# A change to a kernel

A Trainium2 kernel in raw Bass. Each change is traced through the code before it is run; then its result is given, and at the end why.

## The inputs

The reference program's inputs, by name, type and shape:

~~~text
x: float32 [12500, 128]
src: int32 [212500]
dst: int32 [212500]
edge_attr_128: float32 [212500, 128]
edge_weight: float32 [212500]
L0_gnn_eps: float32 []
L0_gnn_W1: float32 [128, 128]
L0_gnn_b1: float32 [128]
L0_gnn_W2: float32 [128, 128]
L0_gnn_b2: float32 [128]
L1_gnn_W1: float32 [128, 128]
L1_gnn_b1: float32 [128]
L1_gnn_W2: float32 [128, 128]
L1_gnn_b2: float32 [128]
L1_gnn_W3: float32 [128, 128]
L1_gnn_b3: float32 [128]
~~~

## The kernel

This version passes the check below.

~~~python
from contextlib import ExitStack
import numpy as np
import concourse.bass as bass
from concourse import mybir
F32 = mybir.dt.float32
BF16 = mybir.dt.bfloat16
I32 = mybir.dt.int32
ALU = mybir.AluOpType
ACT = mybir.ActivationFunctionType
AX_X = mybir.AxisListType.X
P = 128
T = 4
B = P * T
UNROLL = 4
LN2 = float(np.log(2.0))
LN_EPS = 1e-5
EXP_CAP = 2.0 ** 60
Z_CAP = 40.0
GAMMA = 128.0
ONSET, CUTOFF = 0.8, 1.0
EXP_LN_TABLES = 6
def fills(b, slot, ring, per):
    return per // ring * (b - slot) + per
def wait(engine, semaphore, count):
    if not isinstance(count, int) or count > 0:
        engine.wait_ge(semaphore, count)
def landed(n, slot, ring, per=16):
    return per * len(range(slot, n, ring))
def pipeline(engine, n, tail, step):
    head, whole = 2 * UNROLL, n - n % UNROLL
    for s in range(min(head, whole)):
        step(s, s % UNROLL)
    if head < whole:
        with engine.Fori(head // UNROLL, whole // UNROLL) as turn:
            for u in range(UNROLL):
                step(turn * UNROLL + u, u)
    for s in range(whole, n + tail):
        step(s, s % UNROLL)
def program(nc, x_rows, x_cols, src_t, dst_t, prev_t, next_t, dst_rows, base, dist_t, dist_rows,
            edge, mu, ident_in, iota_in, eps, W01, b01, W02, b02, W11, b11, W12, b12, W13, b13, out):
    NG = x_rows.shape[0]
    NB = edge.shape[0]
    NN = NG * B
    AW = NN + P + 1
    NC = NB * T
    CH = NC // T
    assert NB % UNROLL == 0 and CH <= B
    h0_dram = nc.dram_tensor("h0", (NN, P), F32, kind="Internal").ap()
    h1_dram = nc.dram_tensor("h1", (NN, P), F32, kind="Internal").ap()
    x1_dram = nc.dram_tensor("x1_cols", (NG, P, B), F32, kind="Internal").ap()
    filt_dram = nc.dram_tensor("filtered_edges", (NB, P, B), F32, kind="Internal").ap()
    with ExitStack() as ctx:
        def sb(name, shape, dt=F32):
            return ctx.enter_context(nc.sbuf_tensor(name, shape, dt))
        def sem(name):
            return ctx.enter_context(nc.semaphore(name))
        def sems(name, n):
            return [sem(f"{name}{i}") for i in range(n)]
        bank = [ctx.enter_context(nc.psum_tensor(f"bank{i}", [P, B], F32)) for i in range(8)]
        ident = sb("ident", [P, P])
        iota = sb("iota", [P, P])
        ones = sb("ones", [P, P])
        ones_bf = sb("ones_bf", [P, P], BF16)
        minus_bf = sb("minus_bf", [P, P], BF16)
        neg_mu = sb("neg_mu", [P, 1])
        one_eps = sb("one_eps", [P, 1])
        half_pi = sb("half_pi", [P, 1])
        ln_eps = sb("ln_eps", [P, 1])
        w01, w02, w11, w12, w13 = (sb(n, [P, P]) for n in ("w01", "w02", "w11", "w12", "w13"))
        c01, c02, c11, c12, c13 = (sb(n, [P, 1]) for n in ("c01", "c02", "c11", "c12", "c13"))
        c11m, c12m, c13m = (sb(n, [P, 1]) for n in ("c11m", "c12m", "c13m"))
        place = sb("place", [P, NB, T])
        end_place = sb("end_place", [P, NB, T])
        cut_start = sb("cut_start", [P, NC])
        cut_rest = sb("cut_rest", [P, NC])
        code = sb("code", [1, NB], I32)
        acc = sb("acc", [P, AW])
        ga = [sb(f"gathered{i}", [P, B]) for i in range(4)]
        eb = [sb(f"edges{i}", [P, B]) for i in range(4)]
        mb = [sb(f"message{i}", [P, B]) for i in range(2)]
        hot = [sb(f"hot{i}", [P, B]) for i in range(2)]
        spread = [sb(f"spread{i}", [P, B]) for i in range(4)]
        bf = [sb(f"basis{i}", [P, B]) for i in range(2)]
        pair = [sb(f"logs{i}", [P, 2 * B]) for i in range(2)]
        y1, y2 = [t[:, 0:B] for t in pair], [t[:, B:2 * B] for t in pair]
        a1 = [sb(f"hidden{i}", [P, B]) for i in range(2)]
        fo = [sb(f"filtered{i}", [P, B]) for i in range(2)]
        rest_rows, start_rows = mb, [sb(f"start_rows{i}", [P, B]) for i in range(2)]
        rest = bf + y1
        by_node = y1 + y2
        scan, scan_rows = fo, [sb(f"scan_rows{i}", [P, B]) for i in range(2)]
        src_i = sb("src_i", [P, NC + 4 * T], I32)
        idx = [sb(f"idx{i}", [P, T], I32) for i in range(4)]
        stats = [sb(f"stats{i}", [P, T, 6]) for i in range(2)]
        mv = [sb(f"mean_var{i}", [P, T, 2]) for i in range(4)]
        rstd = [sb(f"rstd{i}", [P, T]) for i in range(4)]
        newton = [sb(f"newton{i}", [P, T]) for i in range(4)]
        shift = [sb(f"shift{i}", [P, T]) for i in range(4)]
        dst_i = sb("dst_i", [P, NC], I32)
        prev_i = sb("prev_i", [P, NC], I32)
        next_i = sb("next_i", [P, NC], I32)
        dist_e = sb("dist_e", [P, NC])
        base_i = sb("base_i", [P, NB], I32)
        good = sb("good", [P, NB])
        first_in = sem("first_in")
        const_in = sem("const_in")
        src_in = sem("src_in")
        ends_set = sem("ends_set")
        setup_v = sem("setup_v")
        clamped = sem("clamped")
        cos_done = sem("cos_done")
        bad_ready = sem("bad_ready")
        bad_sum = sem("bad_sum")
        bad_read = sem("bad_read")
        bias_ready = sem("bias_ready")
        codes_ready = sem("codes_ready")
        cuts_ready = sem("cuts_ready")
        xa_in, xb_in, xc_in = sems("xa_in", 4), sems("xb_in", 4), sems("xc_in", 4)
        a_mv, a_rstd, a_shift, a_norm, a_turned, a_acc, a_log, a_newton = (sem("a_" + n) for n in (
            "mv", "rstd", "shift", "norm", "turned", "acc", "log", "newton"))
        b_hid, b_relu, b_mlp, b_x1, b_turned, b_mv, b_rstd, b_shift, b_norm, b_log, b_newton = (
            sem("b_" + n) for n in (
                "hid", "relu", "mlp", "x1", "turned", "mv", "rstd", "shift", "norm", "log", "newton"))
        c_z, c_cap, c_exp, c_log, c_ssp, c_sum = (sem("c_" + n) for n in (
            "z", "cap", "exp", "log", "ssp", "sum"))
        h0_out, h1_out = (sems(n, 2) for n in ("h0_out", "h1_out"))
        x1_out, out_out = (sems(n, 4) for n in ("x1_out", "out_out"))
        acc_ones = sem("acc_ones")
        gathers_due, edge_loops = sem("gathers_due"), sem("edge_loops")
        idx0_set, idx1_set, e_in = sem("idx0_set"), sem("idx1_set"), sems("e_in", 4)
        dist_in, g0_in, filt_out = sems("dist_in", 4), sems("g0_in", 4), sems("filt_out", 2)
        added, hot0, relu0, turned0, win0, acc0 = (sem(n) for n in (
            "added", "hot0", "relu0", "turned0", "win0", "acc0"))
        squared, basis = sem("squared"), sem("basis")
        z1_done, z2_done, exp_pair, cap_pair, log_pair, ssp1, ssp2 = (sem(n) for n in (
            "z1_done", "z2_done", "exp_pair", "cap_pair", "log_pair", "ssp1", "ssp2"))
        e_turned, filtered = sem("e_turned"), sem("filtered")
        f_in, g1_in = (sems(n, 4) for n in ("f_in", "g1_in"))
        masked, h_turned, start_done, rest_done, scanned = (sem(n) for n in (
            "masked", "h_turned", "start_done", "rest_done", "scanned"))
        scan_turned, scan_copied, hot1, win1, acc1 = (sem(n) for n in (
            "scan_turned", "scan_copied", "hot1", "win1", "acc1"))
        block = ctx.enter_context(nc.Block())
        first_consts = [(ident[:], ident_in), (one_eps[:], eps)]
        consts = [
            (dist_e[:], dist_t), (iota[:], iota_in), (neg_mu[:], mu),
            (w01[:], W01), (w02[:], W02), (w11[:], W11), (w12[:], W12), (w13[:], W13),
            (c01[:], b01), (c02[:], b02), (c11[:], b11), (c12[:], b12), (c13[:], b13),
            (dst_i[:], dst_t), (prev_i[:], prev_t), (next_i[:], next_t),
            (base_i[:], base),
        ]
        FIRST, CONSTS = 16 * len(first_consts), 16 * len(consts)
        def rows(tile):
            return tile[:].rearrange("p (t f) -> p t f", t=T)
        node_row, cap_column = bank[7][:, 0:P], bank[7][:, P:P + 1]
        def one_hot(engine, tile, places):
            return engine.tensor_tensor(rows(tile), node_row.unsqueeze(1).to_broadcast([P, T, P]),
                                        places.rearrange("p a t -> p (a t)").unsqueeze(2).to_broadcast([P, T, P]), ALU.is_equal)
        def in_edge_order(tile):
            return tile[:].rearrange("f (p t) -> f t p", t=T)
        def live(s, lag, n):
            return not isinstance(s, int) or 0 <= s - lag < n
        def logs(s, lag, k):
            first = 0 if live(s, lag, NB) else B
            last = 2 * B if live(s, lag + 2, NB) else B
            return pair[k][:, first:last]
        @block.sync
        def _(sp):
            def norm_x(s, u):
                if isinstance(s, int) and s == 1:
                    for tile, dram in first_consts:
                        sp.dma_start(tile, dram).then_inc(first_in, 16)
                if live(s, 0, NG):
                    wait(sp, a_norm, s - 3)
                    sp.dma_start(ga[u][:], x_rows[bass.ds(s, 1)].rearrange("a p c -> (a p) c")).then_inc(xa_in[u], 16)
                if live(s, 3, NG):
                    j, k = s - 3, (u - 3) % 2
                    wait(sp, a_norm, j + 1)
                    sp.dma_start(h0_dram[bass.ds(j * B, B), :].rearrange("(p t) f -> p (t f)", t=T),
                                 mb[k][:]).then_inc(h0_out[k], 16)
            pipeline(sp, NG, 3, norm_x)
            def edges_0(s, u):
                if live(s, 1, NB):
                    b, r = s - 1, (u - 1) % 4
                    wait(sp, squared, b - 3)
                    sp.dma_start(spread[r][:], dist_rows[bass.ds(b, 1)].rearrange("a c -> (a c)").partition_broadcast(P)).then_inc(dist_in[r], 16)
                if live(s, 2, NB):
                    b, r = s - 2, (u - 2) % 4
                    wait(sp, added, b - 3)
                    wait(sp, e_turned, b - 3)
                    sp.dma_start(eb[r][:], edge[bass.ds(b, 1)].rearrange("a p c -> (a p) c")).then_inc(e_in[r], 16)
                if live(s, 6, NB):
                    b, k = s - 6, u % 2
                    wait(sp, filtered, b + 1)
                    sp.dma_start(filt_dram[bass.ds(b, 1)].rearrange("a p c -> (a p) c"), fo[k][:]).then_inc(filt_out[k], 16)
            pipeline(sp, NB, 6, edges_0)
            def mlp_0(s, u):
                if live(s, 0, NG):
                    wait(sp, b_x1, s - 3)
                    sp.dma_start(eb[u][:], x_cols[bass.ds(s, 1)].rearrange("a p c -> (a p) c")).then_inc(xb_in[u], 16)
                if live(s, 4, NG):
                    j = s - 4
                    wait(sp, b_x1, j + 1)
                    sp.dma_start(x1_dram[bass.ds(j, 1)].rearrange("a p c -> (a p) c"), by_node[u][:]).then_inc(x1_out[u], 16)
                if live(s, 7, NG):
                    j, k = s - 7, (u - 7) % 2
                    wait(sp, b_norm, j + 1)
                    sp.dma_start(h1_dram[bass.ds(j * B, B), :].rearrange("(p t) f -> p (t f)", t=T),
                                 mb[k][:]).then_inc(h1_out[k], 16)
            sp.wait_ge(e_turned, NB)
            pipeline(sp, NG, 7, mlp_0)
            for k in range(2):
                sp.wait_ge(filt_out[k], 16 * NB // 2)
            def edges_1(s, u):
                if live(s, 0, NB):
                    r = u
                    wait(sp, rest_done, s - 3)
                    sp.dma_start(eb[r][:], filt_dram[bass.ds(s, 1)].rearrange("a p c -> (a p) c")).then_inc(f_in[r], 16)
            sp.wait_ge(b_x1, NG)
            pipeline(sp, NB, 0, edges_1)
            def last(s, u):
                if live(s, 0, NG):
                    wait(sp, c_sum, s - 3)
                    sp.dma_start(eb[u][:], x1_dram[bass.ds(s, 1)].rearrange("a p c -> (a p) c")).then_inc(xc_in[u], 16)
                if live(s, 2, NG):
                    j, r = s - 2, (u - 2) % 4
                    wait(sp, c_sum, j + 1)
                    sp.dma_start(out[bass.ds(j, 1)].rearrange("a p c -> (a p) c"), ga[r][:]).then_inc(out_out[r], 16)
            sp.wait_ge(rest_done, NB)
            for r in range(4):
                sp.wait_ge(x1_out[r], landed(NG, r, 4))
            pipeline(sp, NG, 2, last)
            for k in range(2):
                sp.wait_ge(h0_out[k], landed(NG, k, 2))
                sp.wait_ge(h1_out[k], landed(NG, k, 2))
            for r in range(4):
                sp.wait_ge(out_out[r], landed(NG, r, 4))
        @block.gpsimd
        def _(pool):
            def gather_0(s, u):
                wait(pool, idx0_set, s + 1)
                wait(pool, added, s - 3)
                pool.sem_inc(gathers_due, 1)
                for t in range(T):
                    pool.indirect_dma_start(
                        out=ga[u][:, t * P:(t + 1) * P], out_offset=None, in_=h0_dram,
                        in_offset=bass.IndirectOffsetOnAxis(ap=idx[u][:, t:t + 1], axis=0)).then_inc(g0_in[u], 16)
            pool.dma_start(src_i[:], src_t).then_inc(src_in, 16)
            for tile, dram in consts:
                pool.dma_start(tile, dram).then_inc(const_in, 16)
            pool.wait_ge(a_norm, NG)
            for k in range(2):
                pool.wait_ge(h0_out[k], landed(NG, k, 2))
            pipeline(pool, NB, 0, gather_0)
            def gather_1(s, u):
                wait(pool, idx1_set, s + 1)
                wait(pool, masked, s - 3)
                pool.sem_inc(gathers_due, 1)
                for t in range(T):
                    pool.indirect_dma_start(
                        out=ga[u][:, t * P:(t + 1) * P], out_offset=None, in_=h1_dram,
                        in_offset=bass.IndirectOffsetOnAxis(ap=idx[u][:, t:t + 1], axis=0)).then_inc(g1_in[u], 16)
            for g in range(NG):
                pool.wait_ge(b_hid, g + 1)
                nc.gpsimd.memset(acc[:, g * B + 1:(g + 1) * B + 1], 1.0).then_inc(acc_ones, 1)
            for k in range(2):
                pool.wait_ge(h1_out[k], landed(NG, k, 2))
            pipeline(pool, NB, 0, gather_1)
            def add_x1(s, u):
                wait(pool, c_ssp, s + 1)
                wait(pool, xc_in[u], fills(s, u, 4, 16))
                wait(pool, out_out[u], fills(s, u, 4, 16) - 16)
                nc.gpsimd.tensor_tensor(ga[u][:], by_node[u][:], eb[u][:], ALU.add).then_inc(c_sum, 1)
            pool.wait_ge(masked, NB)
            pipeline(pool, NG, 0, add_x1)
        @block.scalar
        def _(act):
            def exp_ln_tables():
                act.add_instruction(mybir.InstLoadActFuncSet(
                    name=nc.get_next_instruction_name(), engine=mybir.EngineType.Activation,
                    act_func_set_id=EXP_LN_TABLES))
            exp_ln_tables()
            act.wait_ge(ends_set, 1)
            def near_rstd(r, log_done, rstd_done, j):
                nc.scalar.activation(rstd[r][:], mv[r][:, :, 1], ACT.Ln, bias=ln_eps[:]).then_inc(log_done, 1)
                wait(act, log_done, j + 1)
                nc.scalar.activation(rstd[r][:], rstd[r][:], ACT.Exp, scale=-0.5).then_inc(rstd_done, 1)
            def norm(k, r, group):
                for t in range(T):
                    last = nc.scalar.activation(mb[k][:, t * P:(t + 1) * P], group[:, t * P:(t + 1) * P], ACT.Relu,
                                                bias=shift[r][:, t:t + 1], scale=rstd[r][:, t:t + 1])
                return last
            def norm_a(s, u):
                if live(s, 2, NG):
                    j, k = s - 2, u % 2
                    wait(act, a_shift, j + 1)
                    wait(act, h0_out[k], fills(j, k, 2, 16) - 16)
                    wait(act, a_turned, j - 1)
                    norm(k, (u - 2) % 4, ga[(u - 2) % 4]).then_inc(a_norm, 1)
                if live(s, 0, NG):
                    wait(act, a_mv, s + 1)
                    near_rstd(u, a_log, a_rstd, s)
            pipeline(act, NG, 2, norm_a)
            def edges_0(s, u):
                if live(s, 2, NB + 2):
                    wait(act, cap_pair, s - 1)
                    z = logs(s, 2, u % 2)
                    nc.scalar.activation(z, z, ACT.Ln, bias=0.5, scale=0.5).then_inc(log_pair, 1)
                if live(s, 2, NB):
                    b, k = s - 2, u % 2
                    wait(act, added, b + 1)
                    nc.scalar.activation(mb[k][:], mb[k][:], ACT.Relu).then_inc(relu0, 1)
                if live(s, 0, NB):
                    k = u % 2
                    wait(act, dist_in[u], fills(s, u, 4, 16))
                    wait(act, z1_done, s - 1)
                    nc.scalar.activation(bf[k][:], spread[u][:], ACT.Square, bias=neg_mu[:]).then_inc(squared, 1)
                if live(s, 1, NB):
                    b, k = s - 1, (u - 1) % 2
                    wait(act, z1_done, b + 1)
                    wait(act, ssp1, b - 1)
                    done = nc.scalar.activation(y1[k][:], bank[k][:], ACT.Exp, bias=c11[:])
                    if not live(s, 3, NB):
                        done.then_inc(exp_pair, 1)
                if live(s, 3, NB):
                    b, k = s - 3, (u - 3) % 2
                    wait(act, z2_done, b + 1)
                    wait(act, ssp2, b - 1)
                    nc.scalar.activation(y2[k][:], bank[2 + k][:], ACT.Exp, bias=c12[:]).then_inc(exp_pair, 1)
                if live(s, 0, NB):
                    k = u % 2
                    wait(act, squared, s + 1)
                    nc.scalar.activation(bf[k][:], bf[k][:], ACT.Exp, scale=-GAMMA).then_inc(basis, 1)
            act.wait_ge(bias_ready, 1)
            act.wait_ge(a_turned, NG)
            for k in range(2):
                act.wait_ge(h0_out[k], landed(NG, k, 2))
            pipeline(act, NB, 4, edges_0)
            def mlp_0(s, u):
                if live(s, 0, NG):
                    wait(act, b_hid, s + 1)
                    wait(act, b_mlp, s - 1)
                    nc.scalar.activation(bf[u % 2][:], bank[u % 2][:], ACT.Relu, bias=c01[:]).then_inc(b_relu, 1)
                if live(s, 4, NG):
                    j, k = s - 4, u % 2
                    wait(act, b_shift, j + 1)
                    wait(act, h1_out[k], fills(j, k, 2, 16) - 16)
                    norm(k, u, bank[4 + u]).then_inc(b_norm, 1)
                if live(s, 2, NG):
                    j, r = s - 2, (u - 2) % 4
                    wait(act, b_mv, j + 1)
                    near_rstd(r, b_log, b_rstd, j)
            act.wait_ge(win0, NB)
            pipeline(act, NG, 4, mlp_0)
            act.wait_ge(clamped, 1)
            nc.scalar.activation(cut_rest[:], cut_rest[:], ACT.Sin, bias=half_pi[:], scale=-float(np.pi)).then_inc(cos_done, 1)
            exp_ln_tables()
            def edges_1(s, u):
                if live(s, 3, NB):
                    b, k = s - 3, (u - 3) % 2
                    wait(act, scan_turned, b + 1)
                    wait(act, win1, b - 1)
                    nc.scalar.activation(scan_rows[k][:], bank[4 + k][:], ACT.Copy).then_inc(scan_copied, 1)
                if live(s, 0, NB):
                    k = u % 2
                    wait(act, g1_in[u], fills(s, u, 4, 64))
                    wait(act, h_turned, s - 1)
                    for t in range(T):
                        act.wait_ge(cuts_ready, 1)
                        nc.scalar.activation(start_rows[k][:, t * P:(t + 1) * P], ga[u][:, t * P:(t + 1) * P], ACT.Copy,
                                             scale=cut_start[:, bass.ds(s * T + t, 1)])
                        last = nc.scalar.activation(rest_rows[k][:, t * P:(t + 1) * P], ga[u][:, t * P:(t + 1) * P], ACT.Copy,
                                                    scale=cut_rest[:, bass.ds(s * T + t, 1)])
                    last.then_inc(masked, 1)
            act.wait_ge(b_norm, NG)
            for k in range(2):
                act.wait_ge(h1_out[k], landed(NG, k, 2))
            pipeline(act, NB, 3, edges_1)
            def last(s, u):
                wait(act, c_cap, s + 1)
                nc.scalar.activation(by_node[u][:], by_node[u][:], ACT.Exp).then_inc(c_exp, 1)
                wait(act, c_exp, s + 1)
                nc.scalar.activation(by_node[u][:], by_node[u][:], ACT.Ln, bias=0.5, scale=0.5).then_inc(c_log, 1)
            pipeline(act, NG, 0, last)
        @block.tensor
        def _(pe):
            def turn(out_bank, tile_of):
                for t in range(T):
                    last = nc.tensor.transpose(out_bank[:, t * P:(t + 1) * P], tile_of(t), ident[:])
                return last
            def turn_a(s, u):
                k = u % 2
                wait(pe, a_norm, s + 1)
                wait(pe, a_acc, s - 3)
                turn(bank[u], lambda t: mb[k][:, t * P:(t + 1) * P]).then_inc(a_turned, 1)
            pe.wait_ge(first_in, FIRST)
            pipeline(pe, NG, 0, turn_a)
            pe.wait_ge(bad_ready, 1)
            bad = cut_start
            for c in range(T):
                last = nc.tensor.matmul(bank[4 + c][:, 0:CH], ones[:], bad[:, c * CH:(c + 1) * CH],
                                        start=True, stop=True)
            last.then_inc(bad_sum, 1)
            def edges_0(s, u):
                if live(s, 1, NB):
                    b, k = s - 1, (u - 1) % 2
                    wait(pe, basis, b + 1)
                    wait(pe, ssp1, b - 1)
                    nc.tensor.matmul(bank[k][:], w11[:], bf[k][:], start=True, stop=True).then_inc(z1_done, 1)
                if live(s, 3, NB):
                    b, k = s - 3, (u - 3) % 2
                    wait(pe, ssp1, b + 1)
                    wait(pe, ssp2, b - 1)
                    nc.tensor.matmul(bank[2 + k][:], w12[:], a1[k][:], start=True, stop=True).then_inc(z2_done, 1)
                if live(s, 4, NB):
                    b, r = s - 4, u % 4
                    wait(pe, e_in[r], fills(b, r, 4, 16))
                    wait(pe, filtered, b)
                    turn(bank[4], lambda t: eb[r][:, t * P:(t + 1) * P]).then_inc(e_turned, 1)
                if live(s, 2, NB):
                    b, k = s - 2, u % 2
                    wait(pe, relu0, b + 1)
                    wait(pe, acc0, b)
                    turn(bank[5], lambda t: mb[k][:, t * P:(t + 1) * P])
                    wait(pe, hot0, b + 1)
                    for t in range(T):
                        last = nc.tensor.matmul(bank[6][:, k * P:(k + 1) * P], mb[k][:, t * P:(t + 1) * P],
                                                hot[k][:, t * P:(t + 1) * P], start=(t == 0), stop=(t == T - 1))
                    last.then_inc(win0, 1)
            pe.wait_ge(bad_read, 1)
            pe.wait_ge(a_acc, NG)
            pipeline(pe, NB, 4, edges_0)
            def mlp_0(s, u):
                if live(s, 0, NG):
                    k = u % 2
                    wait(pe, b_relu, s - 1)
                    nc.tensor.matmul(bank[k][:], w01[:], acc[:, bass.ds(s * B + 1, B)], start=True, stop=True).then_inc(b_hid, 1)
                if live(s, 1, NG):
                    j, k = s - 1, (u - 1) % 2
                    wait(pe, b_relu, j + 1)
                    wait(pe, b_x1, j - 1)
                    nc.tensor.matmul(bank[2 + k][:], w02[:], bf[k][:], start=True, stop=True).then_inc(b_mlp, 1)
                if live(s, 2, NG):
                    j, r = s - 2, (u - 2) % 4
                    wait(pe, b_x1, j + 1)
                    wait(pe, b_norm, j - 3)
                    turn(bank[4 + r], lambda t: in_edge_order(by_node[r])[:, t, :]).then_inc(b_turned, 1)
            pe.wait_ge(acc0, NB)
            pe.wait_ge(ssp2, NB)
            pipeline(pe, NG, 2, mlp_0)
            def edges_1(s, u):
                if live(s, 1, NB):
                    b, k = s - 1, (u - 1) % 2
                    wait(pe, masked, b + 1)
                    wait(pe, scanned, b - 1)
                    turn(bank[k], lambda t: start_rows[k][:, t * P:(t + 1) * P])
                    turn(bank[2 + k], lambda t: rest_rows[k][:, t * P:(t + 1) * P]).then_inc(h_turned, 1)
                if live(s, 2, NB):
                    b, k = s - 2, u % 2
                    wait(pe, scanned, b + 1)
                    wait(pe, scan_copied, b - 1)
                    turn(bank[4 + k], lambda t: scan[k][:, t * P:(t + 1) * P]).then_inc(scan_turned, 1)
                if live(s, 3, NB):
                    b, k = s - 3, (u - 3) % 2
                    window = bank[6][:, 0:P]
                    wait(pe, hot1, b + 1)
                    wait(pe, acc1, b)
                    nc.tensor.matmul(window, ones_bf[0:1, :], ones_bf[0:1, :], start=True, stop=False)
                    halves = hot[k][:].bitcast(BF16).rearrange("p (t w two) -> p t w two", t=T, two=2)
                    for t in range(T):
                        nc.tensor.matmul(window, minus_bf[:], halves[:, t, :, 1], start=False, stop=False)
                    wait(pe, scan_copied, b + 1)
                    for t in range(T):
                        last = nc.tensor.matmul(window, scan_rows[k][:, t * P:(t + 1) * P],
                                                hot[k][:, t * P:(t + 1) * P], start=False, stop=(t == T - 1))
                    last.then_inc(win1, 1)
            pe.wait_ge(b_norm, NG)
            pipeline(pe, NB, 3, edges_1)
            def last_product(s, u):
                wait(pe, c_ssp, s - 3)
                nc.tensor.matmul(bank[u][:], w13[:], acc[:, bass.ds(s * B + 1, B)], start=True, stop=True).then_inc(c_z, 1)
            pe.wait_ge(acc1, NB)
            pipeline(pe, NG, 0, last_product)
        @block.vector
        def _(dve):
            steps = [0]
            def link(ins):
                steps[0] += 1
                ins.then_inc(setup_v, 1)
                dve.wait_ge(setup_v, steps[0])
            V = nc.vector
            V.memset(half_pi[:], float(np.pi / 2))
            V.memset(ln_eps[:], LN_EPS)
            V.memset(ones[:], 1.0)
            V.memset(ones_bf[:], 1.0)
            V.memset(minus_bf[:], -1.0)
            V.memset(acc[:, 0:1], 0.0)
            V.memset(acc[:, NN + 1:AW], 0.0).then_inc(ends_set, 1)
            dve.wait_ge(first_in, FIRST)
            V.tensor_scalar(one_eps[:], one_eps[:], 1.0, None, ALU.add)
            def moments(j, k, r, group, mv_done, old_j, old_r, newton_done, shift_done):
                q, y = newton[old_r][:], rstd[old_r][:]
                for t in range(T):
                    if live(j, 0, NG):
                        V.bn_stats(stats[k][:, t, :], group[:, t * P:(t + 1) * P])
                    if live(old_j, 0, NG):
                        if t == 0:
                            V.scalar_tensor_tensor(q, mv[old_r][:, :, 1], LN_EPS, y, ALU.add, ALU.mult).then_inc(newton_done, 1)
                        else:
                            wait(dve, newton_done, old_j * 4 + t)
                        if t == 1:
                            V.tensor_tensor(q, q, y, ALU.mult).then_inc(newton_done, 1)
                        if t == 2:
                            V.tensor_scalar(q, q, -0.5, 1.5, ALU.mult, ALU.add).then_inc(newton_done, 1)
                        if t == 3:
                            V.tensor_tensor(y, y, q, ALU.mult).then_inc(newton_done, 1)
                if live(j, 0, NG):
                    dve.drain()
                    for t in range(T):
                        last = V.bn_aggr(mv[r][:, t, :], stats[k][:, t, :])
                    last.then_inc(mv_done, 1)
                if live(old_j, 0, NG):
                    wait(dve, newton_done, old_j * 4 + 4)
                    V.scalar_tensor_tensor(shift[old_r][:], mv[old_r][:, :, 0], -1.0, y, ALU.mult, ALU.mult).then_inc(shift_done, 1)
            def norm_a(s, u):
                if live(s, 4, NG):
                    j = s - 4
                    wait(dve, a_turned, j + 1)
                    V.tensor_scalar(acc[:, bass.ds(j * B + 1, B)].rearrange("f (p t) -> f t p", t=T),
                                    rows(bank[u]), one_eps[:], None, ALU.mult).then_inc(a_acc, 1)
                if live(s, 0, NG):
                    wait(dve, xa_in[u], fills(s, u, 4, 16))
                    wait(dve, a_norm, s - 3)
                if live(s, 1, NG):
                    wait(dve, a_rstd, s)
                moments(s, u % 2, u, ga[u], a_mv, s - 1, (u - 1) % 4, a_newton, a_shift)
            pipeline(dve, NG, 4, norm_a)
            dve.wait_ge(src_in, 16)
            for u in range(4):
                V.tensor_copy(idx[u][:], src_i[:, u * T:(u + 1) * T]).then_inc(idx0_set, 1)
            dve.wait_ge(const_in, CONSTS)
            V.tensor_scalar(neg_mu[:], neg_mu[:], -1.0, None, ALU.mult)
            V.tensor_scalar(c11m[:], c11[:], -LN2, None, ALU.add)
            V.tensor_scalar(c12m[:], c12[:], -LN2, None, ALU.add)
            V.tensor_scalar(c13m[:], c13[:], -LN2, None, ALU.add).then_inc(bias_ready, 1)
            flat_place, bad, base_e = place[:].rearrange("p b t -> p (b t)"), cut_start[:], base_i[:].unsqueeze(2).to_broadcast([P, NB, T])
            V.tensor_tensor(bad, dst_i[:], prev_i[:], ALU.is_lt)
            link(V.tensor_tensor(place[:], dst_i[:].rearrange("p (b t) -> p b t", t=T), base_e, ALU.subtract))
            link(V.scalar_tensor_tensor(bad, flat_place, 0.0, bad, ALU.is_lt, ALU.add))
            V.scalar_tensor_tensor(bad, flat_place, float(P - 1), bad, ALU.is_gt, ALU.add).then_inc(bad_ready, 1)
            dve.wait_ge(bad_sum, 1)
            per = NB // T
            for c in range(T):
                link(V.tensor_reduce(good[:, c * per:(c + 1) * per],
                                     bank[4 + c][:, 0:CH].rearrange("a (b t) -> a b t", t=T), AX_X, ALU.add))
            V.tensor_scalar(good[:], good[:], 0.5, None, ALU.is_lt).then_inc(bad_read, 1)
            dve.wait_ge(bad_read, 1)
            V.tensor_copy(node_row, iota[:])
            V.memset(cap_column, EXP_CAP)
            V.scalar_tensor_tensor(code[:], base_i[0:1, :], 1.0, good[0:1, :], ALU.add, ALU.mult).then_inc(codes_ready, 1)
            def code_of(b):
                return dve.value_load(code[0:1, bass.ds(b, 1)], min_val=0, max_val=AW - P)
            def into_acc(first, ready, window, one_edge, done):
                with dve.If(first >= 1):
                    ready()
                    window(acc[:, bass.ds(first, P)]).then_inc(done, 1)
                with dve.Else():
                    ready()
                    dve.sem_inc(edge_loops, 1)
                    for t in range(T):
                        with dve.Fori(0, P) as p:
                            one_edge(p, t)
                            dve.drain()
                    dve.drain().then_inc(done, 1)
            def node(b, p, t):
                n = dve.value_load(dst_rows[bass.ds(b, 1), bass.ds(p + t * P, 1)], min_val=0, max_val=NN - 1)
                return acc[:, bass.ds(n + 1, 1)]
            def edges_0(s, u):
                if live(s, 0, NB + 2):
                    wait(dve, exp_pair, s + 1)
                    z = logs(s, 0, u % 2)
                    V.scalar_tensor_tensor(z, z, EXP_CAP, cap_column.to_broadcast([P, z.shape[1]]), ALU.min, ALU.min).then_inc(cap_pair, 1)
                if live(s, 1, NB):
                    first = code_of(s - 1)
                if live(s, 0, NB):
                    k = u % 2
                    wait(dve, g0_in[u], fills(s, u, 4, 64))
                    V.tensor_copy(idx[u][:], src_i[:, bass.ds(s * T + 4 * T, T)]).then_inc(idx0_set, 1)
                    wait(dve, e_in[u], fills(s, u, 4, 16))
                    V.tensor_tensor(mb[k][:], ga[u][:], eb[u][:], ALU.add).then_inc(added, 1)
                    one_hot(V, hot[k], place[:, bass.ds(s, 1), :]).then_inc(hot0, 1)
                if live(s, 1, NB):
                    b, k = s - 1, (u - 1) % 2
                    def ready():
                        wait(dve, win0, b + 1)
                        wait(dve, acc0, b)
                    def window(columns):
                        return V.tensor_tensor(columns, columns, bank[6][:, k * P:(k + 1) * P], ALU.add)
                    def one_edge(p, t):
                        column = node(b, p, t)
                        V.tensor_tensor(column, column, bank[5][:, bass.ds(p + t * P, 1)], ALU.add)
                    into_acc(first, ready, window, one_edge, acc0)
                if live(s, 0, NB + 2):
                    wait(dve, log_pair, s + 1)
                if live(s, 2, NB):
                    b, k = s - 2, u % 2
                    wait(dve, filt_out[k], fills(b, k, 2, 16) - 16)
                    V.scalar_tensor_tensor(fo[k][:], bank[2 + k][:], c12m[:], y2[k][:], ALU.add, ALU.max).then_inc(ssp2, 1)
                if live(s, 0, NB):
                    k = u % 2
                    V.scalar_tensor_tensor(a1[k][:], bank[k][:], c11m[:], y1[k][:], ALU.add, ALU.max).then_inc(ssp1, 1)
                if live(s, 2, NB):
                    b, k = s - 2, u % 2
                    wait(dve, ssp2, b + 1)
                    wait(dve, e_turned, b + 1)
                    V.tensor_tensor(fo[k][:], fo[k][:], bank[4][:], ALU.mult).then_inc(filtered, 1)
            dve.wait_ge(codes_ready, 1)
            dve.wait_ge(a_acc, NG)
            for k in range(2):
                dve.wait_ge(h0_out[k], landed(NG, k, 2))
            pipeline(dve, NB, 2, edges_0)
            def mlp_0(s, u):
                if live(s, 0, NG):
                    k = u % 2
                    wait(dve, b_mlp, s + 1)
                    wait(dve, xb_in[u], fills(s, u, 4, 16))
                    wait(dve, b_turned, s - 3)
                    wait(dve, x1_out[u], fills(s, u, 4, 16) - 16)
                    V.scalar_tensor_tensor(by_node[u][:], bank[2 + k][:], c02[:], eb[u][:], ALU.add, ALU.add).then_inc(b_x1, 1)
                if live(s, 1, NG):
                    wait(dve, b_turned, s)
                    wait(dve, b_norm, s - 4)
                if live(s, 2, NG):
                    wait(dve, b_rstd, s - 1)
                r = (u - 1) % 4
                moments(s - 1, r % 2, r, bank[4 + r], b_mv, s - 2, (u - 2) % 4, b_newton, b_shift)
            for u in range(4):
                dve.wait_ge(g0_in[u], landed(NB, u, 4, 64))
                V.tensor_copy(idx[u][:], src_i[:, u * T:(u + 1) * T]).then_inc(idx1_set, 1)
            pipeline(dve, NG, 2, mlp_0)
            link(V.tensor_scalar(cut_rest[:], dist_e[:], ONSET, CUTOFF, ALU.max, ALU.min))
            V.tensor_scalar(cut_rest[:], cut_rest[:], -ONSET, 1.0 / (CUTOFF - ONSET), ALU.add, ALU.mult).then_inc(clamped, 1)
            starts, ends, flat_end = prev_i[:].bitcast(F32), next_i[:].bitcast(F32), end_place[:].rearrange("p b t -> p (b t)")
            by_batch = starts.rearrange("p (b t) -> p b t", t=T)
            link(V.tensor_tensor(starts, dst_i[:], prev_i[:], ALU.not_equal))
            V.tensor_tensor(by_batch, by_batch, good[:].unsqueeze(2).to_broadcast([P, NB, T]), ALU.mult)
            V.tensor_tensor(ends, dst_i[:], next_i[:], ALU.not_equal)
            dve.wait_ge(cos_done, 1)
            link(V.tensor_scalar(cut_rest[:], cut_rest[:], 1.0, 0.5, ALU.add, ALU.mult))
            link(V.scalar_tensor_tensor(cut_rest[:], dist_e[:], CUTOFF, cut_rest[:], ALU.is_le, ALU.mult))
            link(V.scalar_tensor_tensor(cut_rest[:], dist_e[:], ONSET, cut_rest[:], ALU.is_lt, ALU.max))
            link(V.tensor_tensor(cut_start[:], cut_rest[:], starts, ALU.mult))
            link(V.tensor_tensor(cut_rest[:], cut_rest[:], cut_start[:], ALU.subtract))
            V.scalar_tensor_tensor(flat_end, place[:].rearrange("p b t -> p (b t)"), 1.0, ends, ALU.add, ALU.mult).then_inc(cuts_ready, 1)
            dve.wait_ge(cuts_ready, 1)
            link(V.tensor_scalar(flat_end, flat_end, -1.0, None, ALU.add))
            def edges_1(s, u):
                if live(s, 4, NB):
                    first = code_of(s - 4)
                if live(s, 0, NB):
                    wait(dve, g1_in[u], fills(s, u, 4, 64))
                    V.tensor_copy(idx[u][:], src_i[:, bass.ds(s * T + 4 * T, T)]).then_inc(idx1_set, 1)
                if live(s, 2, NB):
                    b, k = s - 2, u % 2
                    wait(dve, win1, b - 1)
                    one_hot(V, hot[k], end_place[:, bass.ds(b, 1), :]).then_inc(hot1, 1)
                if live(s, 4, NB):
                    b, k, r = s - 4, u % 2, u % 4
                    def ready():
                        wait(dve, win1, b + 1)
                        wait(dve, acc1, b)
                    def window(columns):
                        return V.tensor_tensor(columns, columns, bank[6][:, 0:P], ALU.mult)
                    def one_edge(p, t):
                        column = node(b, p, t)
                        V.tensor_tensor(column, column, rest[r][:, bass.ds(p + t * P, 1)], ALU.mult)
                    into_acc(first, ready, window, one_edge, acc1)
                if live(s, 1, NB):
                    b, k, r = s - 1, (u - 1) % 2, (u - 1) % 4
                    wait(dve, h_turned, b + 1)
                    wait(dve, f_in[r], fills(b, r, 4, 16))
                    wait(dve, acc1, b - 3)
                    V.tensor_tensor(bank[k][:], bank[k][:], eb[r][:], ALU.mult).then_inc(start_done, 1)
                    V.tensor_tensor(rest[r][:], bank[2 + k][:], eb[r][:], ALU.mult).then_inc(rest_done, 1)
                    wait(dve, rest_done, b + 1)
                    wait(dve, scan_turned, b - 1)
                    V.tensor_tensor_scan(scan[k][:], rest[r][:], bank[k][:], 0.0, ALU.mult, ALU.add).then_inc(scanned, 1)
            dve.wait_ge(b_norm, NG)
            link(V.tensor_copy(node_row, iota[:]))
            dve.wait_ge(acc_ones, NG)
            for r in range(4):
                dve.wait_ge(x1_out[r], landed(NG, r, 4))
            pipeline(dve, NB, 4, edges_1)
            def last_group(s, u):
                if live(s, 0, NG):
                    wait(dve, c_z, s + 1)
                    wait(dve, c_sum, s - 3)
                    V.tensor_scalar(by_node[u][:], bank[u][:], c13[:], Z_CAP, ALU.add, ALU.min).then_inc(c_cap, 1)
                if live(s, 1, NG):
                    j, r = s - 1, (u - 1) % 4
                    wait(dve, c_log, j + 1)
                    V.scalar_tensor_tensor(by_node[r][:], bank[r][:], c13m[:], by_node[r][:], ALU.add, ALU.max).then_inc(c_ssp, 1)
            dve.wait_ge(masked, NB)
            pipeline(dve, NG, 1, last_group)
def kernel(x, src, dst, edge_attr_128, edge_weight, L0_gnn_eps, L0_gnn_W1, L0_gnn_b1, L0_gnn_W2,
           L0_gnn_b2, L1_gnn_W1, L1_gnn_b1, L1_gnn_W2, L1_gnn_b2, L1_gnn_W3, L1_gnn_b3):
    import concourse.bacc as bacc
    from concourse.bass_utils import run_bass_kernel_spmd
    x, src, dst, edge_attr_128, edge_weight = (np.asarray(a) for a in (x, src, dst, edge_attr_128, edge_weight))
    n_nodes, n_edges = x.shape[0], src.shape[0]
    groups = -(-(n_nodes + 1) // B)
    batches = -(-n_edges // (UNROLL * B)) * UNROLL
    nodes, edges = groups * B, batches * B
    def padded(a, n, fill):
        out = np.full((n,) + a.shape[1:], fill, a.dtype)
        out[:a.shape[0]] = a
        return out
    xp = padded(x, nodes, 0)
    srcp = padded(src, edges, 0)
    dstp = padded(dst, edges, n_nodes)
    dstp = dstp.reshape(batches, B)
    before = np.full_like(dstp, -1)
    before[:, 1:] = dstp[:, :-1]
    after = np.full_like(dstp, -1)
    after[:, :-1] = dstp[:, 1:]
    dist = padded(edge_weight, edges, 0).reshape(batches, B)
    edge = padded(edge_attr_128, edges, 0).reshape(batches, T, P, P).transpose(0, 2, 1, 3).reshape(batches, P, T * P)
    def by_edge(a):
        return a.reshape(batches, T, P).transpose(2, 0, 1).reshape(P, batches * T)
    arrays = {
        "x_rows": xp.reshape(groups, P, T * P),
        "x_cols": xp.reshape(groups, B, P).transpose(0, 2, 1),
        "src_t": np.pad(by_edge(srcp), ((0, 0), (0, 4 * T))),
        "dst_t": by_edge(dstp), "prev_t": by_edge(before), "next_t": by_edge(after),
        "dst_rows": dstp,
        "base": np.broadcast_to(dstp[:, 0], (P, batches)),
        "dist_t": by_edge(dist),
        "dist_rows": dist,
        "edge": edge,
        "mu": np.linspace(0.0, 1.0, P, dtype=np.float32).reshape(P, 1),
        "ident": np.eye(P, dtype=np.float32),
        "iota": np.broadcast_to(np.arange(P, dtype=np.float32), (P, P)),
        "eps": np.broadcast_to(np.asarray(L0_gnn_eps).reshape(1, 1), (P, 1)),
        "W01": L0_gnn_W1, "b01": np.asarray(L0_gnn_b1).reshape(P, 1),
        "W02": L0_gnn_W2, "b02": np.asarray(L0_gnn_b2).reshape(P, 1),
        "W11": L1_gnn_W1, "b11": np.asarray(L1_gnn_b1).reshape(P, 1),
        "W12": L1_gnn_W2, "b12": np.asarray(L1_gnn_b2).reshape(P, 1),
        "W13": L1_gnn_W3, "b13": np.asarray(L1_gnn_b3).reshape(P, 1),
    }
    arrays = {name: np.ascontiguousarray(a) for name, a in arrays.items()}
    nc = bacc.Bacc("TRN2", target_bir_lowering=False, num_devices=1)
    args = [nc.dram_tensor("in_" + name, a.shape, mybir.dt.from_np(a.dtype), kind="ExternalInput").ap()
            for name, a in arrays.items()]
    out = nc.dram_tensor("out_cols", (groups, P, B), F32, kind="ExternalOutput").ap()
    program(nc, *args, out)
    got = run_bass_kernel_spmd(nc, [{"in_" + name: a for name, a in arrays.items()}], core_ids=[0])
    cols = got.results[0]["out_cols"]
    return cols.transpose(0, 2, 1).reshape(nodes, P)[:n_nodes]
~~~

## The check

Each version is built for the chip and then run in the instruction-level simulator with its race detector on. The run must end, and the outputs must be finite and agree with the reference within bounds. A version can fail by a data race, a semaphore race, a deadlock, NaN or inf, wrong values, a read of memory that it has not written, or a refusal by the build. The simulator fills memory that was never written with NaN and refuses most reads of bytes that still belong to an earlier tile.

## Change 1, to the kernel above

~~~diff
--- before.py
+++ after.py
@@ -129,8 +129,8 @@
         gathers_due, edge_loops = sem("gathers_due"), sem("edge_loops")
         idx0_set, idx1_set, e_in = sem("idx0_set"), sem("idx1_set"), sems("e_in", 4)
         dist_in, g0_in, filt_out = sems("dist_in", 4), sems("g0_in", 4), sems("filt_out", 2)
-        added, hot0, relu0, turned0, win0, acc0 = (sem(n) for n in (
-            "added", "hot0", "relu0", "turned0", "win0", "acc0"))
+        added, hot0, relu0, e_copied, win0, acc0 = (sem(n) for n in (
+            "added", "hot0", "relu0", "e_copied", "win0", "acc0"))
         squared, basis = sem("squared"), sem("basis")
         z1_done, z2_done, exp_pair, cap_pair, log_pair, ssp1, ssp2 = (sem(n) for n in (
             "z1_done", "z2_done", "exp_pair", "cap_pair", "log_pair", "ssp1", "ssp2"))
@@ -186,7 +186,7 @@
                     sp.dma_start(spread[r][:], dist_rows[bass.ds(b, 1)].rearrange("a c -> (a c)").partition_broadcast(P)).then_inc(dist_in[r], 16)
                 if live(s, 2, NB):
                     b, r = s - 2, (u - 2) % 4
-                    wait(sp, added, b - 3)
+                    wait(sp, e_copied, b - 3)
                     wait(sp, e_turned, b - 3)
                     sp.dma_start(eb[r][:], edge[bass.ds(b, 1)].rearrange("a p c -> (a p) c")).then_inc(e_in[r], 16)
                 if live(s, 6, NB):
@@ -310,6 +310,11 @@
                     b, k = s - 2, u % 2
                     wait(act, added, b + 1)
                     nc.scalar.activation(mb[k][:], mb[k][:], ACT.Relu).then_inc(relu0, 1)
+                if live(s, 1, NB):
+                    b, r = s - 1, (u - 1) % 4
+                    wait(act, e_in[r], fills(b, r, 4, 16))
+                    wait(act, added, b)
+                    nc.scalar.activation(bank[5][:], eb[r][:], ACT.Copy).then_inc(e_copied, 1)
                 if live(s, 0, NB):
                     k = u % 2
                     wait(act, dist_in[u], fills(s, u, 4, 16))
@@ -332,6 +337,7 @@
                     wait(act, squared, s + 1)
                     nc.scalar.activation(bf[k][:], bf[k][:], ACT.Exp, scale=-GAMMA).then_inc(basis, 1)
             act.wait_ge(bias_ready, 1)
+            act.wait_ge(bad_read, 1)
             act.wait_ge(a_turned, NG)
             for k in range(2):
                 act.wait_ge(h0_out[k], landed(NG, k, 2))
@@ -421,7 +427,6 @@
                     b, k = s - 2, u % 2
                     wait(pe, relu0, b + 1)
                     wait(pe, acc0, b)
-                    turn(bank[5], lambda t: mb[k][:, t * P:(t + 1) * P])
                     wait(pe, hot0, b + 1)
                     for t in range(T):
                         last = nc.tensor.matmul(bank[6][:, k * P:(k + 1) * P], mb[k][:, t * P:(t + 1) * P],
@@ -560,13 +565,25 @@
             V.scalar_tensor_tensor(code[:], base_i[0:1, :], 1.0, good[0:1, :], ALU.add, ALU.mult).then_inc(codes_ready, 1)
             def code_of(b):
                 return dve.value_load(code[0:1, bass.ds(b, 1)], min_val=0, max_val=AW - P)
-            def into_acc(first, ready, window, one_edge, done):
+            blocks, turned = scan_rows[0], start_rows[0]
+            def turn_blocks(tile):
+                Q = 32
+                V.transpose(blocks[:], tile[:])
+                dve.drain()
+                for q in range(4):
+                    for c in range(4):
+                        V.tensor_copy(rows(turned)[c * Q:(c + 1) * Q, :, q * Q:(q + 1) * Q],
+                                      rows(blocks)[q * Q:(q + 1) * Q, :, c * Q:(c + 1) * Q])
+                dve.drain()
+            def into_acc(first, ready, window, one_edge, done, prepare=None):
                 with dve.If(first >= 1):
                     ready()
                     window(acc[:, bass.ds(first, P)]).then_inc(done, 1)
                 with dve.Else():
                     ready()
                     dve.sem_inc(edge_loops, 1)
+                    if prepare is not None:
+                        prepare()
                     for t in range(T):
                         with dve.Fori(0, P) as p:
                             one_edge(p, t)
@@ -586,8 +603,8 @@
                     k = u % 2
                     wait(dve, g0_in[u], fills(s, u, 4, 64))
                     V.tensor_copy(idx[u][:], src_i[:, bass.ds(s * T + 4 * T, T)]).then_inc(idx0_set, 1)
-                    wait(dve, e_in[u], fills(s, u, 4, 16))
-                    V.tensor_tensor(mb[k][:], ga[u][:], eb[u][:], ALU.add).then_inc(added, 1)
+                    wait(dve, e_copied, s + 1)
+                    V.tensor_tensor(mb[k][:], ga[u][:], bank[5][:], ALU.add).then_inc(added, 1)
                     one_hot(V, hot[k], place[:, bass.ds(s, 1), :]).then_inc(hot0, 1)
                 if live(s, 1, NB):
                     b, k = s - 1, (u - 1) % 2
@@ -598,8 +615,8 @@
                         return V.tensor_tensor(columns, columns, bank[6][:, k * P:(k + 1) * P], ALU.add)
                     def one_edge(p, t):
                         column = node(b, p, t)
-                        V.tensor_tensor(column, column, bank[5][:, bass.ds(p + t * P, 1)], ALU.add)
-                    into_acc(first, ready, window, one_edge, acc0)
+                        V.tensor_tensor(column, column, turned[:, bass.ds(p + t * P, 1)], ALU.add)
+                    into_acc(first, ready, window, one_edge, acc0, lambda: turn_blocks(mb[k]))
                 if live(s, 0, NB + 2):
                     wait(dve, log_pair, s + 1)
                 if live(s, 2, NB):
~~~

### Trace

1. Hunks in order.
 - Semaphore list: `turned0` becomes `e_copied`; the count is unchanged.
 - SP `edges_0`: the refill of `eb[r]` waits on `e_copied` at b-3 instead of `added`.
 - ACT `edges_0`: a new Copy from `eb[r]` to `bank[5]`, b = s-1, waits `e_in[r]` and `added` at b, increments `e_copied`.
 - ACT, before the pipeline: `act.wait_ge(bad_read, 1)`.
 - PE `edges_0`: the transposes of `mb[k]` into `bank[5]` go; the waits stay.
 - DVE: `turn_blocks` uses `scan_rows[0]` and `start_rows[0]`; `into_acc` gains `prepare`.
 - DVE add: waits `e_copied` at s+1 and reads `bank[5]` in place of `eb[u]`.
 - DVE `one_edge`: reads `turned` instead of `bank[5]`.

2. Names. `turned0` had no wait or increment anywhere, so renaming it loses nothing. `e_copied` is incremented only by ACT, once per batch. No buffer is added, so SBUF does not grow.

3. Does the `eb` ring still hold? Its readers are the ACT copy and the PE turn. Load b=4 into `eb[0]` waits `e_copied`>=1 (batch 0 copied) and `e_turned`>=1 (batch 0 turned). Load b=9 into `eb[1]` waits for 6 and 6, so batch 5 is copied and turned. Both readers are covered directly. The ACT wait with r=(u-1)%4: b=5, r=1 gives 4*4+16=32, the second fill; b=0 gives 16. DVE no longer reads `eb` here, so dropping its `e_in` wait is consistent.

4. Handoff of `eb` to `mlp_0`. SP has waited for `e_copied` only up to NB-4, then `sp.wait_ge(e_turned, NB)`, then it overwrites `eb[0]`, which ACT read for batch NB-4. Can that copy be pending? The PE turn of batch NB-1 follows `wait(pe, filtered, b)` with b=NB-1. That increment is DVE's at step NB, after its step NB-1 waited `e_copied`>=NB. The chain ACT, DVE, PE, SP orders every copy before the load.

5. `bank[5]` inside the phase. ACT writes for batch b after `added`>=b, so batch b-1's add has completed its read. DVE reads after `e_copied`>=b+1. At b=0 there is no `added` wait; the earlier users are the column-sum matmul (c=1, `bank[4 + c]`) and DVE's `tensor_reduce`. Each reduction is linked by `setup_v` before the instruction that increments `bad_read`, and `act.wait_ge(bad_read, 1)` precedes the pipeline. The norm phase uses banks 0 to 3 only. PE no longer touches bank 5 in this loop, so no two engines can be there together. The Trainium skill's PSUM page makes collision a matter of bank and quadrant, and these accesses alternate by semaphore.

6. `bank[5]` afterwards. `mlp_0` on PE turns into `bank[4 + r]`, r=1, after `pe.wait_ge(acc0, NB)`. DVE's last `acc0` comes after `added` NB, in step NB. The bank is free by then.

7. Deadlock, first trips.
 - ACT s=0: Square and Exp of batch 0.
 - ACT s=1: copy 0 needs `e_in[0]`, which SP issues at its s=2 without a ring wait. Next Square 1, then Exp into `y1[0]` after `z1_done`>=1, which increments `exp_pair` to 1.
 - DVE s=0: `exp_pair`>=1, `cap_pair`, then `e_copied`>=1, met; `added`=1. It then needs `log_pair`>=1.
 - ACT s=2: `cap_pair`>=1, Ln; relu waits `added`>=1; copy 1 waits `e_in[1]` and `added`>=1. All are available.
 
 DVE s=0 continues to `ssp1`, so the next step is reachable.

8. Deadlock, middle trip s=9. ACT's copy is batch 8 and needs `added`>=8 (DVE step 7) and `e_in` of batch 8. SP step 10 issues that load after `e_turned`>=5, batch 4, PE step 8. PE step 8 needs `basis`>=8 (ACT step 7), `ssp1`>=6 (DVE step 5) and `filtered`>=4 (DVE step 5). DVE step 5 needs ACT up to step 7 for `log_pair`>=6. PE step 7's window for batch 5 needs `relu0`>=6 (ACT step 7), `acc0`>=5 and `hot0`>=6 (DVE step 5). SP's `filtered` wait at step 9 is for batch 3, count 4. Everything required by ACT step 9 lies earlier. DVE step 8 needs `exp_pair`>=9 and `e_copied`>=9, both from ACT step 9, the copy preceding the exponentials. No cycle.

9. Last trips. The final copy is batch NB-1 at ACT s=NB, inside the tail of 4. `live(s, 1, NB)` rejects s=0 and s=NB+1, so `e_copied` ends at NB, matching DVE's wait at s=NB-1.

10. `mb[k]` lifetimes. `turn_blocks(mb[k])` runs after `ready()`: `win0`>=b+1. PE incremented that after `relu0`>=b+1, so the relu result is what DVE reads. The next writer of this slot is DVE's add one step later, behind the drains of the Else branch. On the If branch no transpose reads `mb`, and `win0` orders the PE reads before that add. The removed PE turn leaves no unread wait.

11. Is the block transpose right? VectorE transposes 32x32 blocks separately, as the Trainium skill's VectorE page says. So `blocks[32q+i, t, 32c+j]` = `mb[32q+j, t, 32c+i]`. The copies set `turned[32c+i, t, 32q+j]` = `blocks[32q+i, t, 32c+j]` = `mb[32q+j, t, 32c+i]`. With f=32c+i and p=32q+j that is `turned[f, tP+p] = mb[p, tP+f]`, what PE used to put in `bank[5]`. Loops q, c in 0..3 fill all 128 partitions and all columns, so nothing unwritten is read. Drains stand after the transpose, after the copies and after each edge.

12. Legality. The source is fp32 [128, 512], both dimensions multiples of 32. Each copy has one SBUF input and starts at partitions 0, 32, 64 or 96; output and input may differ in quadrant, since the hang rule needs two SBUF inputs. The add has one PSUM input and one SBUF input. The ACT copy writes 4-byte elements to PSUM. `one_edge` has both SBUF inputs at partition 0. The Trainium skill does not say whether the VectorE transpose takes 4-byte data; this is the one operand question left open.

13. Scratch aliasing. `scan_rows[0]` and `start_rows[0]` are otherwise touched only in `edges_1`, by ACT writes and PE reads. ACT enters there after `b_norm` NG, which depends on DVE's `b_shift` from `mlp_0`, after all `edges_0` work. The call in `edges_1` leaves `prepare` as None, so the scratch is not reused there. Cleared.

14. Values. Copy through fp32 PSUM keeps the edge data, and the sum operands are the same. Copy is used elsewhere under the same table set, and the skill lists copy as filler in every set.

15. Weighing. No fault was found. The riskiest new access is ACT's write of `bank[5]` against DVE's previous add, closed by `wait(act, added, b)`, with `bad_read` closing the first trip. The remaining doubt is the fp32 block transpose. The forecast is that the version passes.

Verdict before the run: it passes the check (chance of passing: 87 in 100).

### Result

The version passed the check. It also gave the right result on a Trainium2 chip.

## Why change 1 passed

A near version failed with a data race:

~~~text
PsumBankConflict: PSUM bank conflict (core 0): PE WRITE(bank5) and the earlier Activation WRITE(bank5) both use PSUM bank 5, partitions 0-31, and nothing orders them: the earlier instruction is Activation instruction #153 and engine PE is only synchronized with Activation instructions through #150.
Prior Instruction I-1356 : ACT Activation wait:S[e_in0]>=16 out=[dt.float32@bank5_set:[[512, 128], [1, 512]]] in=[dt.float32@edges0_set:[[512, 128], [1, 512]], 0, 1, 0] func=ActivationFunctionType.Copy  update:S[e_copied]++1
[cut]
~~~

From that version to this one:

~~~diff
--- before.py
+++ after.py
@@ -338,4 +338,5 @@
                     nc.scalar.activation(bf[k][:], bf[k][:], ACT.Exp, scale=-GAMMA).then_inc(basis, 1)
             act.wait_ge(bias_ready, 1)
+            act.wait_ge(bad_read, 1)
             act.wait_ge(a_turned, NG)
             for k in range(2):
~~~

The easiest place to break is the first use of `bank[5]` by the Activation engine. Before the loop, PE writes that bank in the column-sum product `nc.tensor.matmul(bank[4 + c][:, 0:CH], ...)` at c = 1, and DVE then reduces it. For batch 0, `wait(act, added, b)` has count 0 and emits nothing. `bias_ready` is incremented before `bad_ready`, so it orders neither access. `a_turned` and `h0_out` concern the earlier norm phase. Only `act.wait_ge(bad_read, 1)` puts the Copy after both: `bad_sum` follows the products, each reduction is linked, and `bad_read` follows them.

The near version lacks exactly that line. Its message names the Copy that waits `S[e_in0]>=16` and updates `e_copied`, against a PE write of bank 5 synchronized with Activation only through #150, while the Copy is #153. The PE instruction is cut from the message; it is likely the c = 1 product.

Before the change, PE's own transposes were the writers of `bank[5]` in this loop, after `pe.wait_ge(bad_read, 1)`. Later trips are held by `added` and `e_copied`. The deciding rule, that two engines need an order on one bank and quadrant, is stated by the message and by the Trainium skill's PSUM page.

The trace in hindsight. Step 5 decided it: it found the column-sum product and the reductions as earlier users of `bank[5]`, saw that batch 0 has no `added` wait, and closed this with `bad_read`. The near version's message bears that out. The recounted values agree: 32 for the second fill in step 3, NB-4 in step 4, and the counts 8, 6, 4 and 9 in step 8. Step 12 left open whether VectorE's transpose takes 4-byte data. The build accepted the instruction, and the right result came on the chip too, but no output printed shows that the Else branch ran, so its values on either remain unshown.

To carry over. When another engine becomes the writer of a PSUM bank inside a loop, check its first trip, where ring waits have count 0, against every earlier user of that bank, setup products included, and find the wait on that same engine that follows their last read.
